# A change to a kernel

A Trainium2 kernel in raw Bass. Each change is traced through the code before it is run; then its result is given, and at the end why.

## The inputs

From the reference program:

~~~python
kernel_name = 'mk_xattn_ffn_d2_seqx_r4_43a457'
~~~

The reference program's inputs, by name, type and shape:

~~~text
x: float32 [16, 256, 256]
ctx_1024: float32 [16, 256, 256]
L0_xattn_igate_w: float32 [8, 768]
L0_xattn_igate_b: float32 [8]
L0_xattn_fgate_w: float32 [8, 768]
L0_xattn_fgate_b: float32 [8]
L0_xattn_ln_scale: float32 [256]
L0_ffn_gate_w: float32 [16, 256]
L0_ffn_Wg: float32 [16, 512, 256]
L0_ffn_Wu: float32 [16, 512, 256]
L0_ffn_Wd: float32 [16, 256, 512]
L0_ffn_Ws_g: float32 [512, 256]
L0_ffn_Ws_u: float32 [512, 256]
L0_ffn_Ws_d: float32 [256, 512]
L1_ffn_Wg: float32 [256, 8]
L1_ffn_bg: float32 [8]
L1_ffn_W1: float32 [8, 256, 1024]
L1_ffn_b1: float32 [8, 1024]
L1_ffn_W2: float32 [8, 1024, 256]
L1_ffn_b2: float32 [8, 256]
L1_ffn_gamma: float32 [256]
L1_ffn_beta: float32 [256]
~~~

## The kernel

This version passes the check below. Parts that the changes do not touch are left out, as marked.

~~~python
import numpy as np
import concourse.bass as bass
from concourse import mybir
from contextlib import ExitStack
FP = mybir.dt.float32
BF = mybir.dt.bfloat16
U32 = mybir.dt.uint32
I32 = mybir.dt.int32
FR = mybir.dt.float32r
ALU = mybir.AluOpType
ACT = mybir.ActivationFunctionType
AX = mybir.AxisListType
B, S, D, NH = 16, 256, 256, 8
# ... lines 14 to 30 left out
    def of(self, *key):
        if not self.end:
            return self.sem, 1
        return self.sem, self.at[key]
# ... lines 35 to 42 left out
class Turns:
    def __init__(self, banks):
        self.banks, self.i, self.got = banks, -1, {}
    def take(self, use, sig, *key):
        self.i = (self.i + 1) % len(self.banks)
        bank = self.banks[self.i]
        self.got[use] = bank.t
        return bank.t, bank.take(sig, *key)
    def of(self, *use):
        return self.got.get(use, self.banks[0].t)
# ... lines 53 to 59 left out
def build(nc, A, out):
    ctx = ExitStack()
    with ctx:
# ... lines 63 to 77 left out
        quad = ctx.enter_context(nc.psum_tensor("quad", [128, 4, 512], FP))
        banks = [Bank(quad[:, i, :]) for i in range(4)]
        banks += [Bank(ctx.enter_context(nc.psum_tensor(f"pb{i}", [128, 512], FP))) for i in range(4, 8)]
# ... lines 81 to 84 left out
        class Mem:
            def __init__(self):
                self.st = ExitStack()
            def sb(self, name, shape, dt=FP):
                return self.st.enter_context(nc.sbuf_tensor(name, shape, dt))
# ... lines 90 to 118 left out
        wsh = M1.sb("wsh", [128, 3, 1024], FR)
# ... lines 120 to 166 left out
        v_w, a_w = sig("dve_weights"), sig("act_weights")
# ... lines 168 to 172 left out
        misc = in_turn(banks[6:8])
# ... lines 174 to 184 left out
        def pe_stage1(pe):
# ... lines 186 to 239 left out
                    pe.wait_ge(*a_att.of("V", b))
                for h in range(NH):
                    ins = pe.matmul(quad[:, c, 33 * h:33 * h + 33], Dm[b % 2][:, c, h, :], V[b % 2][:, c, h, :], start=True, stop=True)
                ins.then_inc(*pe_att.up("CV", b, c))
            def state(b):
                pe.wait_ge(*g_att.of("wV", b))
                for k in range(2):
                    ins = pe.matmul(quad[:, 2, 132 * k:132 * k + 132], cb[b % 2][:, 0, 128 * k:128 * k + 128],
                                    wV[b % 2][:, 4 * k:4 * k + 4, :], start=True, stop=True)
                ins.then_inc(*pe_att.up("KV", b))
            def from_state(b):
                pe.wait_ge(*v_att.of("KV", b))
                for k in range(2):
                    ins = pe.matmul(quad[:, 3, 132 * k:132 * k + 132], qT[b % 8][:, k, 128:256], KV[b % 2][:, k, :, :], start=True, stop=True)
                ins.then_inc(*pe_att.up("qKV", b))
            def h_transposed(b):
                bank, was = misc.take(("H", b), v_tail, b, "Hl")
                if was:
                    pe.wait_ge(*was)
                pe.wait_ge(*v_tail.of(b, "Ht"))
                tv = bank[:, :].rearrange("p (k t) -> p k t", k=2)
                for c in range(2):
                    for k in range(2):
                        ins = pe.transpose(tv[:, k, 128 * c:128 * c + 128], Ht[b % 2][:, c, 128 * k:128 * k + 128], ident[:, :])
                ins.then_inc(*pe_tail.up("H", b))
            def router(b):
                bank, was = misc.take(("lg", b), a_tail, "lg", b)
                if was:
                    pe.wait_ge(*was)
                if b == 0:
                    pe.wait_ge(*v_w.of("router"))
                pe.wait_ge(*v_tail.of(b, "Hl"))
                p = b // 2 % 2
                for c in range(2):
                    ts = slice(256 * (b % 2) + 128 * c, 256 * (b % 2) + 128 * c + 128)
                    n = 0
                    for a_ in (Hh, Hl):
                        for k in range(2):
                            ins = pe.matmul(bank[:, 2 * E0 * c:2 * E0 * c + 2 * E0], a_[p][:, k, ts], rthl[:, k, :, :], start=n == 0, stop=n == 3)
                            n += 1
                ins.then_inc(*pe_tail.up("lg", b))
            def up(p, f, m):
                if p or f:
                    pe.wait_ge(*(a_ffn.of("gelu", *prev(p, f)) if m == 0 else v_ffn.of("gf", *prev(p, f))))
                if f == 0 and m == 0:
                    pe.wait_ge(*v_tail.of(2 * p + 1, "Hl"))
                    if p == 0:
                        pe.wait_ge(*v_w.of("ws", 2))
                n = 0
                for w, x in ((wsh, Hh), (wsh, Hl), (wsl, Hh)):
                    for k in range(2):
                        ins = pe.matmul(banks[4 + m].t[:, :], w[:, m, 512 * k + 128 * f:512 * k + 128 * f + 128],
                                        x[p % 2][:, k, :], start=n == 0, stop=n == 5)
                        n += 1
                ins.then_inc(*pe_ffn.up("up", p, f, m))
            def down(p, tt):
                bank, was = misc.take(("dn", p, tt), v_ffn, "ys", p, tt)
                if was:
                    pe.wait_ge(*was)
                if tt == 0:
                    pe.wait_ge(*g_ffn.of("hl", p, 3))
                n = 0
                for f in range(4):
                    for a_, b_ in ((hhs, wsh), (hhs, wsl), (hls, wsh)):
                        ins = pe.matmul(bank[:, 0:256], a_[:, f, 128 * tt:128 * tt + 128], b_[:, 2, 256 * f:256 * f + 256],
                                        start=n == 0, stop=n == 11)
                        n += 1
                ins.then_inc(*pe_ffn.up("dn", p, tt))
            def scores_transposed(r):
                bank, was = misc.take(("sc", r), a_rt, "sc", r)
                if was:
                    pe.wait_ge(*was)
                pe.wait_ge(*v_rt.of("prob", r))
                for c in range(2):
                    ins = pe.transpose(bank[:, 128 * c:128 * c + 128], lgt[r][:, 0, c, :, :], ident[:, :])
                ins.then_inc(*pe_tail.up("sc", r))
            def picks_transposed(r):
                bank, was = misc.take(("ix", r), v_rt, "idx", r)
                if was:
                    pe.wait_ge(*was)
# ... lines 320 to 351 stand in the diff
                        scores_transposed(0)
                    if s % 4 == 2 and 0 <= (s + 2) // 4 < 4:
# ... lines 354 to 359 stand in the diff
                        q_transposed(q)
                    if p1 is not None:
                        up(p1, 0, 0)
                    if s == 16:
                        router(15)
                else:
                    if z is not None and z != 15:
# ... lines 367 to 385 stand in the diff
                        h_transposed(y)
                    if p1 is not None:
                        up(p1, 0, 1)
                    if s == 17:
# ... lines 390 to 395 stand in the diff
            return (p, f - 1) if f else (p - 1, 3)
        def sum_down(v, p, tt):
            v.wait_ge(*pe_ffn.of("dn", p, tt))
            if p:
                v.wait_ge(*acc_st[tt].of(p - 1))
            v.tensor_tensor(ys[tt][:, :], misc.of("dn", p, tt)[:, 0:256], x1[(2 * p + tt // 2) % 6][:, tt % 2, :],
                            ALU.add).then_inc(*v_ffn.up("ys", p, tt))
        def dve_stage1(v):
            v.memset(epsc[:, :], R32 * 1e-6).then_inc(*v_w.up("eps"))
            def norm_x(b):
                s = qsm[b % 2]
                v.wait_ge(*xp_ld[b % 4].of(b))
                for c in range(2):
                    ins = v.bn_stats(s[:, c, 0:6], xp[b % 4][:, c, :])
                ins.then_inc(*v_prep.up("st", b))
                v.wait_ge(*v_prep.of("st", b))
                if b >= 2:
                    v.wait_ge(*v_prep.of("q", b - 2))
                for c in range(2):
                    ins = v.bn_aggr(s[:, c, 6:8], s[:, c, 0:6])
                ins.then_inc(*v_prep.up("ag", b))
            def norm_q(b):
                s = qsm[b % 2]
                v.wait_ge(*g_prep.of("r", b))
                for c in range(2):
                    ins = v.tensor_scalar(xp[b % 4][:, c, :], xp[b % 4][:, c, :], s[:, c, 6:7], s[:, c, 8:9], ALU.subtract, ALU.mult)
                ins.then_inc(*v_prep.up("q", b))
            def forget_1(g):
                v.wait_ge(*pe_prep.of("gate", g))
                if g == 0:
                    v.wait_ge(*small_ld.all())
                bank = misc.of("gate", g)
                v.tensor_scalar(r_z[:, :], bank[:, 256:512], gb[:, 1:2], None, ALU.add).then_inc(*v_prep.up("z0", g))
                v.tensor_scalar(r_ig[:, :], bank[:, 0:256], gb[:, 0:1], None, ALU.add).then_inc(*v_prep.up("rows", g))
                v.wait_ge(*v_prep.of("z0", g))
                v.scalar_tensor_tensor(out=r_e[:, :], in0=r_z[:, :], scalar=-1.0, in1=r_z[:, :],
                                       op0=ALU.mult, op1=ALU.min).then_inc(*v_prep.up("e", g))
            def forget_2(g):
                v.wait_ge(*a_prep.of("ln", g))
                v.scalar_tensor_tensor(out=r_z[:, :], in0=r_z[:, :], scalar=0.0, in1=r_l[:, :],
                                       op0=ALU.min, op1=ALU.subtract).then_inc(*v_prep.up("z", g))
                v.wait_ge(*v_prep.of("z", g))
                v.tensor_tensor_scan(r_cs[:, :], ones[:, 0:256], r_z[:, :], 0.0, ALU.mult, ALU.add).then_inc(*v_prep.up("cs", g))
                v.wait_ge(*v_prep.of("cs", g))
                v.tensor_tensor(r_a[:, :], r_ig[:, :], r_cs[:, :], ALU.subtract).then_inc(*v_prep.up("a", g))
                v.wait_ge(*v_prep.of("a", g))
                v.tensor_tensor_scan(r_M[:, :], r_a[:, :], r_a[:, :], -3.0e38, ALU.max, ALU.max).then_inc(*v_prep.up("M", g))
                v.wait_ge(*v_prep.of("M", g))
                v.tensor_scalar(r_nM[:, :], r_M[:, :], -1.0, None, ALU.mult).then_inc(*v_prep.up("nM", g))
                v.tensor_tensor(r_t[:, :], r_cs[:, :], r_M[:, :], ALU.add).then_inc(*v_prep.up("t", g))
            def weigh_scores(b, c):
                if c == 0:
                    v.wait_ge(*pe_att.of("S", b))
                v.wait_ge(*a_att.of("D", b, c))
                for k in range(2):
                    s0 = 256 * c + 128 * k
                    d = Dm[b % 2][:, c, 4 * k:4 * k + 4, :]
                    v.tensor_tensor(d, quad[:, :, s0:s0 + 128], d, ALU.mult).then_inc(*v_att.up("C", b, c, k))
            def mask_state(b):
                v.wait_ge(*pe_att.of("KV", b))
                v.tensor_tensor(KV[b % 2][:, :, :, :], quad[:, 2, 0:264].rearrange("p (k h d) -> p k h d", k=2, h=4),
                                hm4[:, :].unsqueeze(1).unsqueeze(3).to_broadcast([128, 2, 4, 33]), ALU.mult).then_inc(*v_att.up("KV", b))
            def add_state(b):
                v.wait_ge(*pe_att.of("qKV", b))
                o = Oo[b % 2][:, 1, :, :]
                v.tensor_tensor(o, quad[:, 3, 0:264].rearrange("p (h d) -> p h d", h=8),
                                cols[b // 4 % 2][:, 5, heads(b)].unsqueeze(2).to_broadcast([128, 8, 33]), ALU.mult).then_inc(*v_att.up("O", b))
                v.wait_ge(*v_att.of("O", b))
                v.wait_ge(*pe_att.of("CV", b, 1))
                v.tensor_tensor(o, o, quad[:, 1, 0:264].rearrange("p (h d) -> p h d", h=8), ALU.add).then_inc(*v_att.up("Oa", b))
            def tail_heads(b):
                o, n_, s = Oo[b % 2], nn[b % 2], tsm[b % 2]
                v.wait_ge(*a_att.of("O", b))
                v.wait_ge(*v_att.of("Oa", b))
                v.scalar_tensor_tensor(out=n_[:, 0, :, :], in0=o[:, :, :, 32], scalar=-1.0, in1=o[:, :, :, 32],
                                       op0=ALU.mult, op1=ALU.max).then_inc(*v_tail.up(b, "abs"))
                v.wait_ge(*v_tail.of(b, "abs"))
                v.scalar_tensor_tensor(out=n_[:, 1, :, :], in0=n_[:, 0, :, :], scalar=R32 * 1e-6, in1=cols[b // 4 % 2][:, 2:4, heads(b)],
                                       op0=ALU.add, op1=ALU.max).then_inc(*v_tail.up(b, "max"))
                v.wait_ge(*v_tail.of(b, "max"))
# ... lines 476 to 527 left out
            def gate_up(p, f):
# ... lines 529 to 532 left out
                v.tensor_tensor(gf[:, :], gs[f % 2][:, :], banks[5].t[:, :], ALU.mult).then_inc(*v_ffn.up("gf", p, f))
# ... lines 534 to 588 left out
            def other_weights():
# ... lines 590 to 593 left out
                for m in range(3):
                    v.wait_ge(*a_w.of("ws", m))
                    v.tensor_tensor(wsl[:, m, :], ws_raw(m), wsh[:, m, :], ALU.subtract).then_inc(*v_w.up("ws", m))
# ... lines 597 to 693 left out
        def act_stage1(a):
# ... lines 695 to 729 left out
            def decay(b, c):
                a.wait_ge(*g_att.of("M", b, c))
                if c == 0:
                    if b >= 2:
                        a.wait_ge(*pe_att.of("CV", b - 2, 1))
                    else:
                        a.wait_ge(*v_w.of("ws", 2))
# ... lines 737 to 759 left out
            def gelu(p, f):
# ... lines 761 to 763 left out
                a.activation(gs[f % 2][:, :], banks[4].t[:, :], ACT.Gelu).then_inc(*a_ffn.up("gelu", p, f))
# ... lines 765 to 778 left out
            for s in STEPS1:
# ... lines 780 to 819 left out
                else:
# ... lines 821 to 832 left out
                    if s == -3:
                        for m in range(3):
                            a.wait_ge(*ws_ld.all())
                            a.copy(wsh[:, m, :], ws_raw(m)).then_inc(*a_w.up("ws", m))
# ... lines 837 to 1039 left out
        tb_ex = in_turn(banks[4:6])
        yb_ex = in_turn(banks[6:8])
        g0_ld = ring("first_x_gathered", 4)
        BPS = ((0,), (1,), (2, 3), ())
        def pe_stage2(pe):
# ... lines 1045 to 1052 left out
            def up(x, f, m):
                bank = banks[2 * m + f % 2]
# ... lines 1055 to 1094 left out
        def dve_stage2(v):
# ... lines 1096 to 1104 left out
            def gate_up(x, f):
                v.wait_ge(*a_ex.of("gelu", x, f))
                v.wait_ge(*pe_ex.of("up", x, f, 1))
                v.tensor_tensor(egf[f % 2][:, :], eg[f % 2][:, :], banks[2 + f % 2].t[:, :], ALU.mult).then_inc(*v_ex.up("gf", x, f))
# ... lines 1109 to 1128 left out
        def act_stage2(a):
# ... lines 1130 to 1141 left out
            def gelu(x, f):
# ... lines 1143 to 1145 left out
                a.activation(eg[f % 2][:, :], banks[f % 2].t[:, :], ACT.Gelu).then_inc(*a_ex.up("gelu", x, f))
# ... lines 1147 to 1233 left out
        before = M4.sb("before", [128, NT + 1, 8])
# ... lines 1235 to 1274 left out
        sb3, qb3, tb3 = in_turn(banks[0:2]), in_turn(banks[2:4]), in_turn(banks[4:6])
# ... lines 1276 to 1283 left out
        def pe_stage3(pe):
# ... lines 1285 to 1317 left out
            def logits(j):
                was = banks[6].take(v_l1, "l", j)
# ... lines 1320 to 1324 left out
                for c in range(4):
                    for k in range(2):
                        ins = pe.matmul(banks[6].t[:, 8 * c:8 * c + 8], zT[j % 2][:, k, 128 * c:128 * c + 128], w1r[:, k, :], start=k == 0, stop=k == 1)
                ins.then_inc(*pe_l1.up("l", j))
            def places(j):
                was = banks[7].take(v_r3, j, "place")
# ... lines 1331 to 1333 left out
                pe.matmul(banks[7].t[:, 0:32], stri[:, :], rt3[j % 2][:, 3, :, :], start=True, stop=False)
                pe.matmul(banks[7].t[:, 0:32], ones[:, 0:128], before[:, 4 * j:4 * j + 4, :], start=False, stop=True).then_inc(*pe_l1.up("r", j))
# ... lines 1336 to 1351 left out
            was = banks[6].take(v_r3, "cnt")
            pe.wait_ge(*was)
            pe.matmul(banks[6].t[:, 0:8], ones[:, 0:128], before[:, NT, :], start=True, stop=True).then_inc(*pe_l1.up("n"))
        def dve_stage3(v):
# ... lines 1356 to 1405 left out
            def add_bias(j):
                v.wait_ge(*pe_l1.of("l", j))
                v.tensor_tensor(lg3[j % 2][:, :, :], banks[6].t[:, 0:32].rearrange("p (c x) -> p c x", c=4),
# ... lines 1409 to 1432 left out
                v.tensor_tensor(prd[:, :, :], oh[:, 0, :, :], oh[:, 1, :, :], ALU.add).then_inc(*v_r3.up(p, "both"))
# ... lines 1434 to 1437 left out
            def slots(p):
# ... lines 1439 to 1442 left out
                v.scalar_tensor_tensor(out=slot, in0=io8f[:, :].unsqueeze(1).to_broadcast([128, 4, 8]), scalar=float(REG),
                                       in1=banks[7].t[:, 0:32].rearrange("p (c x) -> p c x", c=4),
# ... lines 1445 to 1488 left out
            v.tensor_copy(cn[:, 2, :], banks[6].t[:, 0:8]).then_inc(*v_r3.up("cnt"))
# ... lines 1490 to 1688 left out
        ab4 = in_turn(banks[1:4])
# ... lines 1690 to 1703 left out
        def pe_stage4(pe):
            def x_transposed(i):
                was = banks[0].take(v_t, "xl", i)
# ... lines 1707 to 1709 left out
                tv = banks[0].t[:, :].rearrange("p (k t) -> p k t", k=2)
# ... lines 1711 to 1733 left out
            def down(i, half):
                n = UNIT[i, 2, half]
                s = hidden(i, half)
                for tt in blocks(i):
                    bank = banks[4 + 2 * (i % 2) + tt]
# ... lines 1739 to 1769 left out
        def dve_stage4(v):
# ... lines 1771 to 1787 left out
            def x_low(i):
                v.wait_ge(*a_t.of("xh", i))
                w = slice(0, width(i))
                v.tensor_tensor(xl[i % 2][:, :, w], banks[0].t[:, :].rearrange("p (k t) -> p k t", k=2)[:, :, w], xh[i % 2][:, :, w],
# ... lines 1792 to 1795 left out
            for n, (i, kind, half) in enumerate(UNITS):
# ... lines 1797 to 1806 left out
                elif half == 1:
# ... lines 1808 to 1811 left out
                    for tt in blocks(i):
                        v.tensor_tensor(y1[i % 2][:, tt, :], banks[4 + 2 * (i % 2) + tt].t[:, 0:256], b2c[i % 4][:, :], ALU.add).then_inc(*v_t.up("y", i, tt))
# ... lines 1814 to 1816 left out
        def act_stage4(a):
# ... lines 1818 to 1831 left out
            def x_high(i):
# ... lines 1833 to 1835 left out
                a.copy(xh[i % 2][:, :, 0:width(i)], banks[0].t[:, :].rearrange("p (k t) -> p k t", k=2)[:, :, 0:width(i)]).then_inc(*a_t.up("xh", i))
# ... lines 1837 to 1842 left out
            for n, (i, kind, half) in enumerate(UNITS):
# ... lines 1844 to 1865 left out
                elif half == 1 and width(i) == TS:
# ... lines 1867 to 2025 left out
        for b in banks:
# ... lines 2027 to 2067 left out
~~~

## The check

Each version is built for the chip and then run in the instruction-level simulator with its race detector on. The run must end, and the outputs must be finite and agree with the reference within bounds. A version can fail by a data race, a semaphore race, a deadlock, NaN or inf, wrong values, a read of memory that it has not written, or a refusal by the build. The simulator fills memory that was never written with NaN and refuses most reads of bytes that still belong to an earlier tile. The race detector takes semaphore waits and drains, with what follows from them, as order. Queue order serves between TensorE's matmuls and transposes, except in the row-tile case below; on another engine it does not order a compute instruction's write after an earlier compute instruction's read, whatever the distance. It also counts as data races, when nothing orders them, two engines on one PSUM bank and 32-partition quadrant, reads included; two matmuls from different row tiles of one tiling mode into one bank and quadrant; and two Pool instructions in which different Q7 cores both read or both write the same 16 partitions, the cores being counted from each operand's start partition. A wait on an engine's compute instruction covers its earlier compute instructions. Most reads of SBUF or PSUM bytes last written under another tensor's name are refused, padding included.

## Change 1, to the kernel above

~~~diff
--- before.py
+++ after.py
@@ -320,32 +320,46 @@
                 pe.wait_ge(*v_rt.of("ixf", r))
                 pe.transpose(bank[0:32, 0:128], ixf[:, :], ident[:, :])
                 pe.transpose(bank[0:32, 128:256], vals[:, :], ident[:, :]).then_inc(*pe_tail.up("ix", r))
+            def keep_warm(n):
+                for i in range(n):
+                    pe.matmul(banks[5].t[:, :], wsh[:, 0, 0:128], wsh[:, 1, 0:512], start=True, stop=True)
             for s in STEPS1:
                 x, y, z, q = seq(s), seq(s - 1), seq(s - 2), seq(s + 7)
                 p, p1 = pair_of(s // 2 - 2), pair_of(s // 2 - 1)
+                cold = -2 <= s < 4
                 if x is not None:
                     scores(x)
                 if s % 2 == 0:
                     if p is not None:
                         up(p, 1, 0)
+                    elif cold:
+                        keep_warm(3)
                     if z is not None:
                         router(z)
                     if p is not None:
                         up(p, 1, 1)
+                    elif cold:
+                        keep_warm(3)
                     if x is not None:
                         values(x, 0)
                     if p is not None:
                         up(p, 2, 0)
+                    elif cold:
+                        keep_warm(3)
                     if x is not None:
                         state(x)
                     if y is not None:
                         h_transposed(y)
                     if p is not None:
                         up(p, 2, 1)
+                    elif cold:
+                        keep_warm(3)
                     if x is not None:
                         values(x, 1)
                     if p is not None:
                         up(p, 3, 0)
+                    elif cold:
+                        keep_warm(3)
                     if x is not None:
                         from_state(x)
                     if s == 10:
@@ -354,6 +368,8 @@
                         gate_cols((s + 2) // 4)
                     if p is not None:
                         up(p, 3, 1)
+                    elif cold:
+                        keep_warm(3)
                     if s == 18:
                         picks_transposed(1)
                     if q is not None:
@@ -367,19 +383,27 @@
                         router(z)
                     if p is not None:
                         down(p, 0)
+                    elif cold:
+                        keep_warm(3)
                     if s % 4 == 1 and 0 <= (s + 3) // 4 < 4:
                         gates((s + 3) // 4)
                     if p is not None:
                         down(p, 1)
+                    elif cold:
+                        keep_warm(3)
                     if x is not None:
                         values(x, 0)
                         state(x)
                     if p is not None:
                         down(p, 2)
+                    elif cold:
+                        keep_warm(3)
                     if x is not None:
                         values(x, 1)
                     if p is not None:
                         down(p, 3)
+                    elif cold:
+                        keep_warm(3)
                     if x is not None:
                         from_state(x)
                     if y is not None:
@@ -390,6 +414,9 @@
                         scores_transposed(1)
                     if s == 13:
                         picks_transposed(0)
+                    if s == -3:
+                        pe.wait_ge(*a_w.of("ws", 1))
+                        keep_warm(16)
                     if q is not None:
                         q_transposed(q)
         def prev(p, f):
~~~

### Trace

**Step 1. The diff, in order.**
- New helper `keep_warm(n)`: n matmuls into all of `banks[5].t`, stationary `wsh[:, 0, 0:128]`, moving `wsh[:, 1, 0:512]`, `start=True, stop=True`, no increment.
- `cold = -2 <= s < 4`, a host-side flag.
- Even branch: six `elif cold: keep_warm(3)`, each paired with an `if p is not None` around `up(p, ...)`.
- Odd branch: four more, paired with `down(p, 0..3)`.
- Odd branch, `s == -3`: `pe.wait_ge(*a_w.of("ws", 1))`, then `keep_warm(16)`, before `q_transposed(q)`.
No allocation, increment or other engine's stream changes.

**Step 2. Operand legality.** `wsh` is `[128, 3, 1024]` in FR. The stationary slice is [128, 128] and the moving slice [128, 512], both FR. The output is [128, 512] fp32 = 2048 bytes per partition, exactly one bank, within the limit of 512 columns. `up` already uses 128-column slices of `wsh` as stationary, and `down` uses `wsh` slices as moving, so both roles have users. All 128 rows and columns are used, so there is one row tile at position (0, 0). Legal.

**Step 3. Which trips run.** At s = -2, -1, 0, 1, 2, 3, `s // 2 - 2` is -3, -3, -2, -2, -1, -1. No such pair exists, so p is None as far as the printed use shows, and every `elif cold` is taken. The count is 3 even steps × 6 × 3 = 54, plus 3 odd steps × 4 × 3 = 36, plus 16, for 106 matmuls. At s = 4, `cold` is false and p is 0. No step runs both `up(p, ...)` and its warm branch.

**Step 4. Is `wsh` written before the first read?** ACT at s = -3 runs `a.copy(wsh[:, m, :], ws_raw(m)).then_inc(*a_w.up("ws", m))` for m = 0, 1, 2. PE's first warm matmul follows `pe.wait_ge(*a_w.of("ws", 1))`. That wait covers m = 1, and the earlier copy m = 0 on the same engine. Each copy writes all 1024 columns, so columns 0:128 of block 0 and 0:512 of block 1 are written. Block 2 is not read. The later groups at s = -2 and beyond stand behind the same wait in PE's stream. `s == -3` is odd, and the test sits in the odd branch, so it does run. It closes on the wait.

**Step 5. Does anything rewrite `wsh` under those reads?** The shown writer is the ACT copy at s = -3. The copy m = 2 may overlap the warm matmuls, but it writes block 2, disjoint from blocks 0 and 1. DVE only reads `wsh` when forming `wsl`. Later reads by `up` and `down` sit behind these matmuls on PE, so whatever orders the end of `wsh` after those reads also covers the new ones.

**Step 6. Bank 5, the first real result.** `p1 = pair_of(s // 2 - 1)` is pair 0 at s = 2 and s = 3. At s = 2, `up(0, 0, 0)` writes `banks[4 + 0]`. At s = 3, `up(0, 0, 1)` writes `banks[5]`. Could a warm matmul land on bank 5 after that, before DVE reads it? At s = 3 the four warm sites stand in the places of `down(p, 0..3)`, all above `up(p1, 0, 1)`. After it come only the tests for s == 17, 13 and -3, and then q work. At s = 4 `cold` is false. No warm matmul follows the value.

Does stale accumulation survive? `up` has `start=n == 0`. The Trainium skill's page on PSUM says `first_mm` clears the written bits over the whole bank and overwrites, so the warm product is discarded on all 512 columns.

**Step 7. Bank 5, a conflict with another engine.** DVE reads it in `v.tensor_tensor(gf[:, :], gs[f % 2][:, :], banks[5].t[:, :], ALU.mult)`. The shown dependency is on the f = 0 result, since `up(0, 1, 0)` at s = 4 waits for `a_ffn.of("gelu", 0, 0)` and later m = 1 trips wait for `gf`. The waits in `gate_up` are left out, but the read cannot be right in the passing version without following `up(0, 0, 1)`. The warm matmuls are earlier on PE. The Trainium skill's TensorE page says matmuls complete in program order, so that increment covers them.

Who else owns bank 5 in stage 1? `misc = in_turn(banks[6:8])` owns 6 and 7. The attention parts shown use `quad`, banks 0 to 3, and `gelu` reads `banks[4]`. The printed `banks[4:6]` turns belong to stages 2 and 3, long after s = 3. Also, `up(0, 0, 1)` itself takes bank 5 with no release wait, which fits a bank with no earlier user. No printed line puts another engine on it before s = 4.

**Step 8. Write after write.** Warm matmuls overwrite one another, and `up(0, 0, 1)` overwrites the last. All are TensorE, in the same row tile, so queue order serves. No drain is needed.

**Step 9. Semaphores.** `keep_warm` increments nothing, so `pe_ffn`, `pe_att` and `pe_tail` counts are unchanged. The new wait uses the value recorded for key ("ws", 1), the same key DVE already waits on through `a_w.of("ws", m)`. It is a monotone threshold on one engine's ordered increments, and no clear is near it.

**Step 10. Can the new wait deadlock?** PE at s = -3 now holds `q_transposed(seq(4))` until ACT has made two copies. Before it, `s % 4 == 1` holds for -3, so `gates(0)` has been issued, and ACT or DVE work that depends on the first gates is not blocked. The copies wait on `ws_ld.all()`. Does ACT wait for the fifth sequence's transposed q before reaching those copies, or does the load queue behind something needing it? ACT's lines 821 to 832 and the queue of `ws_ld` are left out. No printed line makes ACT need that q first. The cycle remains possible but unshown.

**Step 11. Numbers.** The products are finite sums of 128 weight products in a bank nobody reads before it is overwritten. No output changes.

**Step 12. Weighing.** The riskiest new access is the bank 5 write at s = 3. It is closed by the position of `up(p1, 0, 1)` after all the warm sites and by its `start=n == 0`. The reads of `wsh` are closed by `a_w.of("ws", 1)`. A deadlock through the unseen part of ACT's step -3 is the remaining risk. The forecast is that the version passes.

Verdict before the run: it passes the check (chance of passing: 86 in 100).

### Result

The version passed the check. It also gave the right result on a Trainium2 chip.

## Why change 1 passed

A near version failed with a data race:

~~~text
PsumBankConflict: PSUM bank conflict (core 0): PE WRITE(pb4) and the earlier Activation READ(pb4) both use PSUM bank 4, partitions 0-31, and nothing orders them: the earlier instruction is Activation instruction #104 and engine PE is only synchronized with Activation instructions through #102.
Prior Instruction I-14584 : ACT Activation wait:S[pe_shared]>=1 out=[dt.float32@gs0_set:[[512, 128], [1, 512]]] in=[dt.float32@pb4_set:[[512, 128], [1, 512]], 0, 1, 0] func=ActivationFunctionType.Gelu  update:S[act_shared]++1
[cut]
~~~

From that version to this one:

~~~diff
--- before.py
+++ after.py
@@ -323,5 +323,5 @@
             def keep_warm(n):
                 for i in range(n):
-                    pe.matmul(banks[4 + i % 2].t[:, :], wsh[:, 0, 0:128], wsh[:, 1, 0:512], start=True, stop=True)
+                    pe.matmul(banks[5].t[:, :], wsh[:, 0, 0:128], wsh[:, 1, 0:512], start=True, stop=True)
             for s in STEPS1:
                 x, y, z, q = seq(s), seq(s - 1), seq(s - 2), seq(s + 7)
~~~

The place most easily broken is s = 3, the last trip with `cold` true. At s = 2, `up(p1, 0, 0)` for pair 0 has already put its result in `banks[4]`, which ACT reads in `a.activation(gs[f % 2][:, :], banks[4].t[:, :], ACT.Gelu)`. The four warm sites of s = 3 then issue with no wait on that read.

This version is safe because `keep_warm` writes only `banks[5].t`. Pair 0's value for that bank comes from `up(p1, 0, 1)`, which PE issues after all four sites of s = 3. Its first matmul has `start=n == 0`, so it overwrites the warm product. At s = 4, `cold` is false.

The near version differs only in `banks[4 + i % 2]`, which puts i = 0 and i = 2 of each group of three on `banks[4]`. Its message names PE WRITE(pb4) against the Activation READ(pb4), a Gelu writing `gs0`: instruction #104, with PE synchronized only through #102. The PE write is likely a warm matmul of s = 3.

The deciding rule is that PE and ACT on one PSUM bank and quadrant need a semaphore order. The check, the message and the Trainium skill's PSUM page all state it. The `wsh` reads are covered by `pe.wait_ge(*a_w.of("ws", 1))`.

The trace in hindsight. The forecast was right. Step 6 decided it: no warm matmul comes after the bank 5 value of `up(0, 0, 1)`. The recount gives 54 + 36 + 16 = 106 matmuls.

Step 3 rested on the unprinted `pair_of`. Step 5 took the shown writer of `wsh` as the only one. Step 7 inferred the left-out waits of `gate_up`, and that nothing else uses bank 5 early. Step 10 left a deadlock through ACT's left-out lines open; the pass closes that doubt, and finds no race in those of steps 5 and 7. The trace did not say that bank 4 would have failed at the same sites.

To carry over. When filler matmuls without waits are added to a PE stream, list for each site the last real result in the target bank and its reader. Where they share a bank and quadrant, the filler must come before the bank's first real result, or be ordered after the readers of the results issued before it.
